# A change to a kernel

A Trainium2 kernel in raw Bass. Each change is traced through the code before it is run; then its result is given, and at the end why.

## The inputs

From the reference program:

~~~python
kernel_name = 'mk_conv_preact_d1_conv_nchw512_e91004'
_drawn_inputs = setup_inputs
def setup_inputs(seed: int = 0):
    np.random.seed(seed)
    _w = jnp.asarray
    def _rec_inputs():
        import jax
        import jax.numpy as jnp
        _gk = jax.random.key(seed)
        x = -7.109e-05 + 0.9999 * jax.random.normal(jax.random.fold_in(_gk, 1), (2, 512, 256, 256), jnp.float32)
        return x
    x = _rec_inputs()
    def _L0_conv_setup():
        import jax, jax.numpy as jnp
        import numpy as np
        B, C, H, W = (2, 512, 256, 256)
        EPS = 1e-05
        def _dwconv(x, k):
            return jax.lax.conv_general_dilated(x, k, window_strides=(1, 1), padding='VALID', dimension_numbers=('NCHW', 'OIHW', 'NCHW'), feature_group_count=x.shape[1])
        def _bn_relu(y, gamma, beta):
            m = jnp.mean(y, axis=(0, 2, 3), keepdims=True)
            v = jnp.var(y, axis=(0, 2, 3), keepdims=True)
            yn = (y - m) * jax.lax.rsqrt(v + EPS)
            return jax.nn.relu(yn * gamma.reshape(1, -1, 1, 1) + beta.reshape(1, -1, 1, 1))
        key = jax.random.key(seed)
        ks = jax.random.split(key, 11)
        inp = {'x': jax.random.normal(ks[0], (B, C, H, W), dtype=jnp.float32), 'w1': jax.random.normal(ks[1], (C, 1, H, 1), dtype=jnp.float32) * 0.05, 'w2': jax.random.normal(ks[2], (C, 1, 1, W), dtype=jnp.float32) * 0.05, 'g1': jax.random.uniform(ks[3], (C,), dtype=jnp.float32) + 0.5, 'b1': jax.random.normal(ks[4], (C,), dtype=jnp.float32) * 0.1, 'g2': jax.random.uniform(ks[5], (C,), dtype=jnp.float32) + 0.5, 'b2': jax.random.normal(ks[6], (C,), dtype=jnp.float32) * 0.1, 'lw1': jax.random.normal(ks[7], (2 * C, C), dtype=jnp.float32) * 0.02, 'lb1': jax.random.normal(ks[8], (2 * C,), dtype=jnp.float32) * 0.02, 'lw2': jax.random.normal(ks[9], (C, 2 * C), dtype=jnp.float32) * 0.02, 'lb2': jax.random.normal(ks[10], (C,), dtype=jnp.float32) * 0.02}
        return inp
    _L0_conv_all = _L0_conv_setup()
    _L0_conv_in = {k: v for k, v in _L0_conv_all.items() if k in ('w1', 'w2', 'g1', 'b1', 'g2', 'b2', 'lw1', 'lb1', 'lw2', 'lb2', )}
    del _L0_conv_all
    return {
        "x": x,
        "L0_conv_w1": _L0_conv_in["w1"],
        "L0_conv_w2": _L0_conv_in["w2"],
        "L0_conv_g1": _L0_conv_in["g1"],
        "L0_conv_b1": _L0_conv_in["b1"],
        "L0_conv_g2": _L0_conv_in["g2"],
        "L0_conv_b2": _L0_conv_in["b2"],
        "L0_conv_lw1": _L0_conv_in["lw1"],
        "L0_conv_lb1": _L0_conv_in["lb1"],
        "L0_conv_lw2": _L0_conv_in["lw2"],
        "L0_conv_lb2": _L0_conv_in["lb2"],
    }
def setup_inputs(seed=0):
    import zlib
    import numpy as np
    out = dict(_drawn_inputs(seed))
    spreads = {}
    factors = {'L0_conv_w1': 3.719,
     'L0_conv_w2': 181.262,
     'L0_conv_g1': 8.0,
     'L0_conv_b1': 17.115,
     'L0_conv_b2': 8.0,
     'L0_conv_lb1': 200.0,
     'L0_conv_lb2': 200.0,
     'L0_conv_g2': 8.0}
    for name, (base, spread) in spreads.items():
        noise = np.random.default_rng([zlib.crc32(name.encode()), seed]).standard_normal(out[name].shape)
        drawn = base * np.exp(spread * noise) if base else spread * noise
        out[name] = jnp.asarray(drawn.astype(out[name].dtype))
    for name, factor in factors.items():
        out[name] = (out[name] * factor).astype(out[name].dtype)
    return out
~~~

## The kernel

This version passes the check below. Parts that the changes do not touch are left out, as marked.

~~~python
import concourse.bass as bass
from concourse import mybir
from contextlib import ExitStack
P = 128
B, C, H, W = 2, 512, 256, 256
G = 32
CG = C // G
E = P // CG
JR = H // E
JH = JR // 2
UNITS = 2 * G
S = 9
HALF = JH * W
QG = 4
Q = G // QG
# ... lines 16 to 23 left out
DVE_ROWS = JH - POOL_ROWS
SET = 4
SETS = 4
LEFT = 32
FIRST = UNITS // 2
FG = G // 2
FQ = Q // 2
RING3 = 19
# ... lines 32 to 65 stand in the diff
    STORES[last_slot(_i)].append(("last", _i))
def landed(slot, key):
    return 16 * (LOADS[slot].index(key) + 1)
def written(slot, key):
    return 16 * (STORES[slot].index(key) + 1)
def conv_preact(nc, x, w1, w2, g1, b1, g2, b2, w2_rows, lw1, lb1, lw2, lb2, out):
# ... lines 72 to 75 left out
    AX = mybir.AxisListType
    x_v = x.rearrange("b (g c) (e j) w -> g (c e) b (j w)", c=CG, e=E)
    out_v = out.rearrange("b (g c) (e j) w -> g (c e) b (j w)", c=CG, e=E)
    with ExitStack() as ctx:
# ... lines 80 to 83 left out
        def sem(name):
            return ctx.enter_context(nc.semaphore(name))
        xs = sb("xs", [P, S, HALF])
        lw1_sb = xs[:, 3].rearrange("p (t o k) -> p t o k", t=CT, o=HT)
        lw2_sb = xs[:, 7].rearrange("p (o c) -> p o c", o=HT)
        taps = sb("taps", [P, 2, JR, 2 * CG])
# ... lines 90 to 107 left out
        row_mask = sb("row_mask", [P, 2])
# ... lines 109 to 121 left out
        y_part = sb("y_part", [P, 2, B * W])
        y_sum = sb("y_sum", [P, G, B])
        sq_sum = sb("sq_sum", [P, 2, G, B])
        nmean, var = sb("nmean", [P, QG * B + B]), sb("var", [P, QG * B + B])
        rstd_a = sb("rstd_a", [P, FQ, QG * B + B])
        nmr_a = sb("nmr_a", [P, FQ, QG * B + B])
        rstd_b = sb("rstd_b", [P, FG, 2 * B])
        nmr_b = sb("nmr_b", [P, FG, 2 * B])
# ... lines 130 to 141 left out
        prob_g = sb("prob_g", [P, G])
        scale = sb("scale", [P, B, G])
        shift = sb("shift", [P, B, G])
        ps_w2 = [pb("ps_w2_0"), pb("ps_w2_1")]
        ps_part = [pb("ps_part0"), pb("ps_part1")]
        ps_y1 = pb("ps_y1")
        ps_y2 = pb("ps_y2")
        ps_m = pb("ps_m")
        ps_l = pb("ps_l")
        x_loaded = [sem(f"x_loaded{s}") for s in range(S)]
        x_stored = [sem(f"x_stored{s}") for s in range(S)]
# ... lines 153 to 158 left out
        taps_ready = sem("taps_ready")
# ... lines 160 to 163 left out
        pe_read_x = sem("pe_read_x")
        rows_done = sem("rows_done")
        multiplied = sem("multiplied")
        added = sem("added")
        tree_done = sem("tree_done")
        squared = sem("squared")
        y2_done = sem("y2_done")
        part_copied = sem("part_copied")
        folded = sem("folded")
        y2_turned = sem("y2_turned")
        lw1_turned, lw1_copied = sem("lw1_turned"), sem("lw1_copied")
        mixed_ready, mixed_copied = sem("mixed_ready"), sem("mixed_copied")
        bias_done, bias_copied = sem("bias_done"), sem("bias_copied")
        moments_ready = sem("moments_ready")
        var_ready, rstd_ready = sem("var_ready"), sem("rstd_ready")
        off_ready, z_done = sem("off_ready"), sem("z_done")
        bn_ready, affine_ready, relu_done = sem("bn_ready"), sem("affine_ready"), sem("relu_done")
        dots_ready, logits_ready = sem("dots_ready"), sem("logits_ready")
        exp_asked, exp_done = sem("exp_asked"), sem("exp_done")
# ... lines 183 to 214 stand in the diff
                if n == 0 and s in (3, 7):
                    sp.wait_ge(mixed_copied, CT)
                    sp.wait_ge(bias_copied, 1)
                elif n:
                    before = LOADS[s][n - 1]
                    if before in STORES[s]:
                        sp.wait_ge(x_stored[s], written(s, before))
                    else:
                        free_of_statistics(before[1], before[2])
# ... lines 224 to 233 stand in the diff
            sp.dma_start(w1_sb[:], w1).then_inc(w1_loaded, 16)
            load(0, 1)
            load(1, 0)
            load(1, 1)
            sp.dma_start(w2_sb, w2).then_inc(w2_loaded, 16)
            for i, v in enumerate((g1, b1, g2, b2)):
                sp.dma_start(affine_in[:, i], v.unsqueeze(0).to_broadcast([GB, CG, G])).then_inc(small_loaded, 16)
            sp.dma_start(lb1_sb[:], lb1).then_inc(small_loaded, 16)
            sp.dma_start(bias[:], lb2).then_inc(small_loaded, 16)
            load(2, 0)
            load(2, 1)
            sp.dma_start(lw1_sb.rearrange("p (t b) o k -> p t b (o k)", b=B),
                         lw1.rearrange("(t p b) o -> p t b o", p=P, b=B)).then_inc(lw1_loaded, 16)
            sp.dma_start(lw2_sb, lw2.rearrange("(o p) c -> p o c", p=P)).then_inc(lw2_loaded, 16)
            for u in range(3, FIRST):
# ... lines 249 to 275 stand in the diff
        @block.gpsimd
        def _(pool):
            n = [0]
            def then_wait(ins):
                n[0] += 1
                ins.then_inc(pool_step, 1)
                pool.wait_ge(pool_step, n[0])
# ... lines 283 to 316 left out
            def tree_unit(u):
                g = u // 2
                for b in range(B):
# ... lines 320 to 328 left out
                    ).then_inc(multiplied, 1)
                for b in range(B):
                    pool.wait_ge(multiplied, 2 * u + b + 1)
# ... lines 332 to 339 left out
                for b in range(B):
                    pool.wait_ge(added, 4 * u + 2 + b + 1)
# ... lines 342 to 371 stand in the diff
                then_wait(nc.gpsimd.tensor_tensor(bn_rstd[:], bn_var[:], minus_half[:, 0:2], ALU.pow))
                if q:
                    pool.wait_ge(relu_done, 2 * q)
                then_wait(nc.gpsimd.tensor_tensor(bn_a[:], bn_rstd[:], affine[:, :, 0, q], ALU.mult))
                then_wait(nc.gpsimd.tensor_tensor(bn_m[:], bn_mv[:, :, 0], bn_a[:], ALU.mult))
# ... lines 377 to 393 left out
            for u in range(FIRST):
                tree_unit(u)
                setup(u)
                if u % 2 == 0 and u:
                    g = u // 2 + 1
                    pool.wait_ge(pe_read_x, 2 * (g - 1))
                    build(g)
                for q in range(FQ - 1):
                    if 2 * u == stage(q, 20):
                        group_factors(q)
                    if 2 * u == stage(q, 24):
                        channel_factors(q)
            group_factors(FQ - 1)
# ... lines 407 to 417 stand in the diff
            def spread_w2(g):
                if g >= 2:
                    pe.wait_ge(rows_done, SETS * 4 * (g - 1))
                    if g - 2 < FG:
                        pe.wait_ge(w2_copied, g - 1)
                nc.tensor.matmul(ps_w2[g % 2][:, 0:W], spread[:, g % GB, :], w2_c[:, g // GB, :],
                                 start=True, stop=True).then_inc(w2_ready, 1)
            def convolve(u):
                g, hf = u // 2, u % 2
                s = [slot_of(u, b) for b in range(B)]
                if hf == 0:
                    pe.wait_ge(taps_ready, g + 1)
                    if g >= 2:
                        pe.wait_ge(part_copied, 2 * (g - 1))
                for b in range(B):
                    pe.wait_ge(x_loaded[s[b]], landed(s[b], ("x", u, b)))
                for j in range(JH):
                    a = j % 4
# ... lines 436 to 441 stand in the diff
                q, a = g // QG, g % QG
                pe.wait_ge(part_copied, 2 * (g + 1))
                if a == 0 and q:
                    pe.wait_ge(z_done, 4 * q)
                    if q == FQ:
                        pe.wait_ge(prob_copied, 1)
                nc.tensor.matmul(ps_y1[32 * a:32 * a + 32, :], fold4[:], y_part[:, g % 2],
                                 start=True, stop=True).then_inc(folded, 1)
            def turn_rows(q):
                if q < FQ:
                    pe.wait_ge(y2_done, 2 * QG * (q + 1))
                else:
                    pe.wait_ge(rows_done, SETS * 4 * QG * (q + 1))
                if q:
                    pe.wait_ge(dots_ready, 2 * q)
                for e in range(E):
                    for a in range(QG):
                        last = nc.tensor.matmul(
                            ps_y2[32 * a:32 * a + 32, :].rearrange("p (b e j) -> p b e j", b=B, e=E)[:, :, e],
# ... lines 461 to 472 stand in the diff
                    pe.wait_ge(masks_summed, 1)
                    pe.wait_ge(filter_copied, 1)
# ... lines 475 to 494 stand in the diff
                    pe.wait_ge(lw1_copied, 2 * o)
                for t in range(CT):
                    last = nc.tensor.transpose(ps_m[:, t * P:(t + 1) * P], lw1_sb[:, t, o, :], ident[:])
                last.then_inc(lw1_turned, 1)
            def mix(t, os):
                if t and os[0] == 0:
                    pe.wait_ge(mixed_copied, t)
                for o in os:
                    last = nc.tensor.matmul(
                        ps_l[:], lw1_sb[:, t, o, :], lw2_sb[:, o, :], start=(o == 0), stop=(o == HT - 1))
                if os[-1] == HT - 1:
                    last.then_inc(mixed_ready, 1)
# ... lines 507 to 512 left out
            def add_logits(q):
                row, h = q // FQ, q % FQ // 2
                if q % FQ == 0:
                    pe.wait_ge(bias_copied, 1)
                    if row:
                        pe.wait_ge(exp_done, row)
                    nc.tensor.matmul(ps_l[0:1, :], one[:], bias[:], start=True, stop=False)
                pe.wait_ge(dots_ready, 2 * (q + 1))
                for b in range(B):
                    last = nc.tensor.matmul(ps_l[0:1, :], dots[:, q, b:b + 1], mixed[:, B * h + b, :],
                                            start=False, stop=(q % FQ == FQ - 1 and b == B - 1))
                if q % FQ == FQ - 1:
                    last.then_inc(logits_ready, 1)
            def spread_prob(row):
                pe.wait_ge(prob_ready, row + 1)
                for t in range(CT):
                    last = nc.tensor.matmul(ps_y1[:, t:t + 1], prob[:, t * P:(t + 1) * P], exp_sum[:],
                                            start=True, stop=True)
                last.then_inc(prob_turned, 1)
                pe.wait_ge(prob_copied, row + 1)
                nc.tensor.matmul(ps_m[:, 0:G], same[:], prob_m[:].rearrange("p l t -> p (l t)"),
                                 start=True, stop=True).then_inc(prob_spread, 1)
# ... lines 535 to 551 stand in the diff
                    pe.wait_ge(taps_summed, 1)
                    sums = tap_part[:].rearrange("p i (h d a) -> p i h d a", d=2, a=QG)
                    for d in range(2):
                        for a in range(QG):
                            last = nc.tensor.matmul(ps_m[32 * a:32 * a + 32, 8 * d:8 * d + 8], own2[:, d],
                                                    sums[:, :, :, d, a], start=True, stop=True)
                    last.then_inc(filter_sums, 1)
# ... lines 559 to 564 left out
                if 6 <= u <= 13:
                    if u == 6:
                        pe.wait_ge(lw2_loaded, 16)
                        pe.wait_ge(lw1_copied, 2 * HT)
# ... lines 569 to 589 stand in the diff
            def square(u, b):
# ... lines 591 to 597 stand in the diff
                act.wait_ge(w2_ready, g + 1)
                if g >= 2:
                    act.wait_ge(multiplied, 4 * (g - 1))
                nc.scalar.activation(w2_copy[:, g % 2], ps_w2[g % 2][:, 0:W], ACT.Identity
                                     ).then_inc(w2_copied, 1)
            def copy_parts(g):
                act.wait_ge(pe_read_x, 2 * (g + 1))
                if g >= 2:
                    act.wait_ge(folded, g - 1)
# ... lines 607 to 612 stand in the diff
                    nc.scalar.activation(
                        lw1_sb[:, :, o, :].rearrange("p t (a d c) -> p d t a c", d=2, a=QG)[:, d],
                        ps_m[:].rearrange("p (t d a c) -> p d t a c", t=CT, d=2, a=QG)[:, d], ACT.Identity
                    ).then_inc(lw1_copied, 1)
            def copy_mixed(t):
                act.wait_ge(mixed_ready, t + 1)
                nc.scalar.activation(mixed[:, t, :], ps_l[:], ACT.Identity).then_inc(mixed_copied, 1)
            def copy_bias():
# ... lines 621 to 628 stand in the diff
                if q:
                    act.wait_ge(dots_ready, 2 * q)
                if q == FQ:
                    act.wait_ge(prob_turned, 1)
                for i, y in enumerate((ps_y1, ps_y2)):
                    for b in range(B):
                        nc.scalar.activation(z[:, i, b * W:(b + 1) * W], y[:, b * W:(b + 1) * W], ACT.Identity,
                                             scale=r[:, b:b + 1], bias=off[:, i, b:b + 1]).then_inc(z_done, 1)
            def rectify(q):
                act.wait_ge(affine_ready, q + 1)
                for i, to in enumerate((z[:, 0], ps_y2[:])):
                    nc.scalar.activation(to, z[:, i], ACT.Relu, scale=bn_a[:, i:i + 1],
                                         bias=bn_b[:, i:i + 1]).then_inc(relu_done, 1)
# ... lines 642 to 645 left out
            def scaled_by_act(s, g, done, count):
                nc.scalar.activation(xs[:, s, :], xs[:, s, :], ACT.Identity,
                                     scale=scale[:, 0, g:g + 1], bias=shift[:, 0, g:g + 1]).then_inc(done, 1)
                act.wait_ge(done, count)
            def store(u, b, s):
                act.dma_start(out_v[u // 2, :, b, part_of(u)], xs[:, s, :]).then_inc(x_stored[s], 16)
            def rework(r):
                s = rework_slot(r)
# ... lines 654 to 662 stand in the diff
                    square(u, b)
                    if b == 0 and u % 2 == 0 and u:
                        copy_parts(u // 2 - 1)
                    if b == 0 and u % 2 and u // 2 + 1 < FG:
# ... lines 667 to 673 left out
                    for q in range(FQ - 1):
                        if 2 * u + b == stage(q, 23):
                            normalise(q)
                        if 2 * u + b == stage(q, 27):
                            rectify(q)
            copy_parts(FG - 1)
            normalise(FQ - 1)
            rectify(FQ - 1)
            exponential(0)
# ... lines 683 to 711 stand in the diff
                store(u, 1, last_slot(i))
        @block.vector
        def _(dve):
            n = [0]
            def then_wait(ins):
                n[0] += 1
                ins.then_inc(dve_step, 1)
                dve.wait_ge(dve_step, n[0])
            def setup(h):
                if h == 1:
                    dve.wait_ge(w1_loaded, 16)
                    dve.wait_ge(w2_loaded, 16)
                    for i, w in enumerate((w1_sb[:], w2_sb)):
                        last = nc.vector.tensor_reduce(tap_part[:, i], w, AX.X, ALU.add)
# ... lines 726 to 739 left out
            def multiply_rows(u, b):
# ... lines 741 to 749 left out
                rows = DVE_ROWS if u < FIRST else JH
                for first in range(0, rows, SET):
                    if sets[0] >= 2:
                        dve.wait_ge(rows_done, sets[0] - 1)
                    for j in range(first, min(first + SET, rows)):
                        row = (u % 2) * JH + j
                        last = nc.vector.scalar_tensor_tensor(
                            out=mul_junk[:, sets[0] % 2, j - first, :], in0=xs[:, s, j * W:(j + 1) * W], scalar=1.0, saturate=False,
                            in1=ps_w2[g % 2][:, 0:W], op0=ALU.mult, op1=ALU.mult,
                            accum_out=y2s[:, g % (2 * QG), b, row:row + 1])
                    last.then_inc(rows_done, 1)
                    sets[0] += 1
            def finish_rows(u):
                first = (u % 2) * JH + DVE_ROWS
                dve.wait_ge(tree_done, 2 * (u + 1))
# ... lines 765 to 774 stand in the diff
                then_wait(nc.vector.tensor_scalar(nmean[:, 0:width], ps_m[:, 0:width], -1.0, None, ALU.mult))
                then_wait(nc.vector.scalar_tensor_tensor(
                    out=var[:, 0:width], in0=ps_m[:, 0:width], scalar=1.0, in1=nmean[:, 0:width],
                    op0=ALU.mult, op1=ALU.mult))
                then_wait(nc.vector.tensor_tensor(ps_m[:, 64:64 + width], ps_m[:, width:2 * width], var[:, 0:width],
                                                  ALU.add))
                nc.vector.tensor_scalar(var[:, 0:width], ps_m[:, 64:64 + width], 0.0, EPS, ALU.max, ALU.add
                                        ).then_inc(var_ready, 1)
            def channel_moments(q):
                if q:
                    dve.wait_ge(affine_ready, q)
                for i in range(2):
                    dve.wait_ge(z_done, 4 * q + 2 * (i + 1))
                    last = nc.vector.bn_stats(bn_st[:, i], z[:, i])
                then_wait(last)
                for i in range(2):
                    last = nc.vector.bn_aggr(bn_mv[:, i], bn_st[:, i])
                last.then_inc(bn_ready, 1)
            def dot_products(q):
                dve.wait_ge(relu_done, 2 * (q + 1))
                for b in range(B):
                    nc.vector.scalar_tensor_tensor(
                        out=z[:, 1, b * W:(b + 1) * W], in0=z[:, 0, b * W:(b + 1) * W], scalar=1.0,
                        in1=ps_y2[:, b * W:(b + 1) * W], op0=ALU.mult, op1=ALU.mult,
                        accum_out=dots[:, q, b:b + 1]).then_inc(dots_ready, 1)
# ... lines 800 to 809 left out
            def coefficients_first_half(row):
# ... lines 811 to 813 left out
                for t in range(CT // 2):
                    nc.vector.tensor_tensor(views[0][:, t], facts[0][:, t], p_a[:, t], ALU.mult)
                    last = nc.vector.tensor_tensor(views[1][:, t], facts[1][:, t], p_a[:, t], ALU.mult)
                return last
            def coefficients_second_half(row):
                views = [t[:, row, FG:].rearrange("p (t l) -> p t l", l=GB) for t in (scale, shift)]
                facts = [t[:, :, row].rearrange("p (t l) -> p t l", l=GB) for t in (rstd_b, nmr_b)]
                nc.vector.tensor_tensor(views[0], facts[0], p_of_group[:, CT // 2:], ALU.mult)
                return nc.vector.tensor_tensor(views[1], facts[1], p_of_group[:, CT // 2:], ALU.mult)
            def scaled_by_dve(s, b, g):
# ... lines 824 to 837 stand in the diff
                    if b == 0 and u:
                        finish_rows(u - 1)
                    setup(2 * u + b)
                    for q in range(FQ - 1):
# ... lines 842 to 850 left out
            dot_products(FQ - 1)
            softmax(0)
            then_wait(coefficients_first_half(0))
            nc.vector.tensor_scalar(scale[:, 0, 0:FG], scale[:, 0, 0:FG], 1.0, None, ALU.add).then_inc(coefs_ready, 1)
# ... lines 855 to 881 stand in the diff
            then_wait(coefficients_second_half(1))
            then_wait(nc.vector.tensor_scalar(scale[:, 1], scale[:, 1], 1.0, None, ALU.add))
            for i, u in enumerate(LAST_ORDER):
                s = last_slot(i)
                if i >= HELD:
                    dve.wait_ge(x_loaded[s], landed(s, ("last", i)))
                scaled_by_dve(s, 1, u // 2).then_inc(scaled_last, 1)
def kernel(**inputs):
# ... lines 890 to 906 left out
    for name, v in laid.items():
        arrays[f"in_{name}"] = np.ascontiguousarray(v)
        args.append(nc.dram_tensor(f"in_{name}", v.shape, mybir.dt.from_np(v.dtype), kind="ExternalInput").ap())
# ... lines 910 to 913 left out
~~~

## The check

Each version is built for the chip and then run in the instruction-level simulator with its race detector on. The run must end, and the outputs must be finite and agree with the reference within bounds. A version can fail by a data race, a semaphore race, a deadlock, NaN or inf, wrong values, a read of memory that it has not written, or a refusal by the build. The simulator fills memory that was never written with NaN and refuses most reads of bytes that still belong to an earlier tile.

## Change 1, to the kernel above

~~~diff
--- before.py
+++ after.py
@@ -32,34 +32,39 @@
 KEPT = 4
 HELD = 5
 REWORK = FIRST - KEPT
-AHEAD = 3
-REWORK_AT = [u for u in range(FIRST + 1, UNITS - 4) if u not in (FIRST + 9, FIRST + 18)]
+REWORK_AT = list(range(FIRST + 1, UNITS - 6)) + [UNITS - 5, UNITS - 3]
+ACT_SCALES = G - 3
 LAST_ORDER = list(range(UNITS - HELD, UNITS)) + list(range(UNITS - HELD))
+def position(u, b):
+    return 2 * u + b if u < FIRST else 4 * (u // 2) + 2 * b + u % 2
+SEQUENCE = sorted(((u, b) for u in range(UNITS) for b in range(B)), key=lambda h: position(*h))
+def filters_before(u, b):
+    return u + 1 if u < FIRST else position(u, b) + 1 - FIRST
 def slot_of(u, b):
     if u < RING3:
         return u % 3 + 4 * b
     if u < FIRST:
         return u % 4 + 4 * b
     if b == 0:
-        return u % 4
-    return 8 if u == UNITS - 3 else 4 + u % 2 + 2 * (u >= UNITS - 2)
+        return (4, 5, 0, 1)[u % 4]
+    return {UNITS - 5: 2, UNITS - 2: 4, UNITS - 1: 5}.get(u, 6 + u % 2)
 def rework_slot(r):
-    return (8, 6, 7)[r % AHEAD]
+    return (8, 2, 3)[r % 3]
 def last_slot(i):
-    return (5, 4, 8, 6, 7, 0, 1, 2, 3)[i % S]
+    return (2, 6, 7, 4, 5, 3, 8, 0, 1)[i % S]
 LOADS = [[] for _ in range(S)]
 STORES = [[] for _ in range(S)]
-for _u in range(FIRST):
-    for _b in range(B):
-        LOADS[slot_of(_u, _b)].append(("x", _u, _b))
-for _u in range(FIRST, UNITS):
-    for _b in range(B):
-        LOADS[slot_of(_u, _b)].append(("x", _u, _b))
+for _u, _b in SEQUENCE[:2 * FIRST]:
+    LOADS[slot_of(_u, _b)].append(("x", _u, _b))
+for _u in range(FIRST - KEPT, FIRST):
+    STORES[slot_of(_u, 0)].append(("x", _u, 0))
 for _r in range(REWORK):
-    LOADS[rework_slot(_r)].insert(len(LOADS[rework_slot(_r)]) - 1, ("re", _r))
+    LOADS[rework_slot(_r)].append(("re", _r))
     STORES[rework_slot(_r)].append(("re", _r))
-for _u in range(FIRST - KEPT, UNITS):
-    STORES[slot_of(_u, 0)].append(("x", _u, 0))
+for _u, _b in SEQUENCE[2 * FIRST:]:
+    LOADS[slot_of(_u, _b)].append(("x", _u, _b))
+    if _b == 0:
+        STORES[slot_of(_u, 0)].append(("x", _u, 0))
 for _i in range(UNITS):
     if _i >= HELD:
         LOADS[last_slot(_i)].append(("last", _i))
@@ -183,32 +188,33 @@
         prob_ready, prob_turned, prob_copied, prob_spread, prob_taken = (
             sem(n) for n in ("prob_ready", "prob_turned", "prob_copied", "prob_spread", "prob_taken"))
         coefs_ready = sem("coefs_ready")
-        scaled_first, scaled_kept, reworked, scaled_last = (
-            sem(n) for n in ("scaled_first", "scaled_kept", "reworked", "scaled_last"))
+        scaled_kept = [sem("scaled_kept_dve"), sem("scaled_kept_act")]
+        scaled_first = [sem("scaled_first_dve"), sem("scaled_first_act")]
+        group_coefs, reworked, scaled_last = (sem(n) for n in ("group_coefs", "reworked", "scaled_last"))
         block = ctx.enter_context(nc.Block())
         def bc(ap, n):
             return ap.unsqueeze(len(ap.shape)).to_broadcast(list(ap.shape) + [n])
         def stage(q, n):
             return 16 * q + n
-        def batch_of(g):
-            return g // QG if g < FG else FQ + g - FG
-        def quad_of_batch(k):
-            if k < FQ:
-                return k
-            g = FG + k - FQ
-            if g == G - 1:
-                return Q - 1
-            return g // QG - 1 if g % QG == 0 and g > FG else None
+        def batch_of(g, b):
+            return g // QG if g < FG else FQ + 2 * (g - FG) + b
+        def group_of(k):
+            return (QG * k, None) if k < FQ else (FG + (k - FQ) // 2, (k - FQ) % 2)
+        def quad_of(k):
+            g, b = group_of(k)
+            return g // QG if k < FQ or (b and g % QG == QG - 1) else None
+        def width_of(k):
+            return QG * B + B if k < FQ else 1 if quad_of(k) is None else 1 + B
         def part_of(u):
             return slice((u % 2) * HALF, (u % 2 + 1) * HALF)
         @block.sync
         def _(sp):
             def free_of_statistics(u, b):
-                sp.wait_ge(rows_done, SETS * (2 * u + b + 1))
-                sp.wait_ge(squared, 2 * u + b + 1)
+                sp.wait_ge(rows_done, SETS * (position(u, b) + 1))
+                sp.wait_ge(squared, position(u, b) + 1)
                 if u < FIRST:
-                    sp.wait_ge(multiplied, 2 * u + b + 1)
-                sp.wait_ge(pe_read_x, u + 1)
+                    sp.wait_ge(multiplied, position(u, b) + 1)
+                sp.wait_ge(pe_read_x, filters_before(u, b))
             def load(u, b):
                 s = slot_of(u, b)
                 n = LOADS[s].index(("x", u, b))
@@ -224,10 +230,12 @@
                 sp.dma_start(xs[:, s, :], x_v[u // 2, :, b, part_of(u)]).then_inc(x_loaded[s], 16)
             def load_again(r):
                 s = rework_slot(r)
-                if r >= AHEAD:
-                    sp.wait_ge(x_stored[s], written(s, ("re", r - AHEAD)))
-                elif r:
-                    free_of_statistics(FIRST - 3 + r, 1)
+                n = LOADS[s].index(("re", r))
+                if n:
+                    before = LOADS[s][n - 1]
+                    if before[0] == "x":
+                        before = ("x", FIRST - KEPT + s, 0)
+                    sp.wait_ge(x_stored[s], written(s, before))
                 sp.dma_start(xs[:, s, :], x_v[r // 2, :, 0, part_of(r)]).then_inc(x_loaded[s], 16)
             sp.dma_start(w2_c[:], w2_rows.rearrange("(t p) w -> p t w", p=P)).then_inc(w2c_loaded, 16)
             load(0, 0)
@@ -249,27 +257,26 @@
                 for b in range(B):
                     load(u, b)
             load_again(0)
-            load(FIRST, 1)
-            load(FIRST + 1, 1)
-            load_again(1)
-            load_again(2)
+            for u, b in SEQUENCE[2 * FIRST:2 * FIRST + 4]:
+                load(u, b)
             for i in range(0, KEPT, 2):
                 u = FIRST - KEPT + i
-                sp.wait_ge(scaled_first, i // 2 + 1)
+                sp.wait_ge(scaled_kept[0], i // 2 + 1)
                 sp.dma_start(out_v[u // 2, :, 0, part_of(u)], xs[:, slot_of(u, 0), :]
                              ).then_inc(x_stored[slot_of(u, 0)], 16)
-            for u in range(FIRST, UNITS):
-                load(u, 0)
-                if u >= FIRST + 2:
-                    load(u, 1)
-                if u + 1 in REWORK_AT:
-                    load_again(AHEAD + REWORK_AT.index(u + 1))
+            load_again(1)
+            for g in range(FG + 1, G):
+                for b in range(B):
+                    for hf in range(2):
+                        load(2 * g + hf, b)
+                    if 2 * g + b in REWORK_AT:
+                        load_again(REWORK_AT.index(2 * g + b) + 1)
             for i in range(HELD, UNITS):
                 s, u = last_slot(i), LAST_ORDER[i]
-                if i < S:
-                    sp.wait_ge(x_stored[s], written(s, ("x", UNITS - S + i, 0)))
-                else:
-                    sp.wait_ge(x_stored[s], written(s, ("last", i - S)))
+                before = LOADS[s][LOADS[s].index(("last", i)) - 1]
+                if i >= S:
+                    before = ("last", i - S)
+                sp.wait_ge(x_stored[s], written(s, before))
                 sp.dma_start(xs[:, s, :], x_v[u // 2, :, 1, part_of(u)]).then_inc(x_loaded[s], 16)
             for s in range(S):
                 sp.wait_ge(x_stored[s], 16 * len(STORES[s]))
@@ -342,30 +349,25 @@
                     nc.gpsimd.tensor_tensor(tree[:, u % 2, b], prod[:, b, :, 0:32], prod[:, b, :, 32:64],
                                             ALU.add).then_inc(tree_done, 1)
             def group_factors(k):
-                q = quad_of_batch(k)
+                q, width = quad_of(k), width_of(k)
+                g, b = group_of(k)
                 if k < FQ:
-                    r, m, width = rstd_a[:, k], nmr_a[:, k], QG * B + B
+                    r, m = rstd_a[:, k], nmr_a[:, k]
                 else:
-                    r, m, width = rstd_b[:, k - FQ], nmr_b[:, k - FQ], (B if q is None else 2 * B)
+                    r, m = rstd_b[:, g - FG, b:], nmr_b[:, g - FG, b:]
                 pool.wait_ge(var_ready, k + 1)
                 def factors(cols):
                     then_wait(nc.gpsimd.tensor_tensor(r[:, cols], var[:, cols], minus_half[:, cols], ALU.pow))
                     return nc.gpsimd.tensor_tensor(m[:, cols], nmean[:, cols], r[:, cols], ALU.mult)
-                def offsets():
+                if q is not None:
+                    then_wait(factors(slice(width - B, width)))
                     if q:
                         pool.wait_ge(z_done, 4 * q)
                     nc.gpsimd.tensor_tensor(
                         off[:], m[:, width - B:width].unsqueeze(1).to_broadcast([P, 2, B]),
                         bc(tap_sum[:, q % 2, :, q // 2], B), ALU.mult).then_inc(off_ready, 1)
-                if k < FQ:
-                    then_wait(factors(slice(width - B, width)))
-                    offsets()
-                    factors(slice(0, width - B)).then_inc(rstd_ready, 1)
-                else:
-                    factors(slice(0, width)).then_inc(rstd_ready, 1)
-                    if q is not None:
-                        pool.wait_ge(rstd_ready, k + 1)
-                        offsets()
+                    width -= B
+                factors(slice(0, width)).then_inc(rstd_ready, 1)
             def channel_factors(q):
                 pool.wait_ge(bn_ready, q + 1)
                 then_wait(nc.gpsimd.tensor_tensor(bn_var[:], bn_mv[:, :, 1], eps[:], ALU.add))
@@ -407,11 +409,12 @@
             channel_factors(FQ - 1)
             for g in range(FG, G):
                 if g + 1 < G:
-                    pool.wait_ge(pe_read_x, 2 * g)
+                    pool.wait_ge(pe_read_x, filters_before(2 * g - 1, 1))
                     build(g + 1)
                 if g % QG == 2 and g // QG - 1 >= FQ:
                     channel_factors(g // QG - 1)
-                group_factors(batch_of(g))
+                for b in range(B):
+                    group_factors(batch_of(g, b))
             channel_factors(Q - 1)
         @block.tensor
         def _(pe):
@@ -436,6 +439,20 @@
                     last = nc.tensor.matmul(
                         ps_part[g % 2][32 * a:32 * a + 32, :], taps[:, g % 2, hf * JH + j, :],
                         xs[:, s[0]:s[1] + 1:s[1] - s[0], j * W:(j + 1) * W],
+                        start=(hf == 0 and j < 4), stop=(hf == 1 and j >= JH - 4))
+                last.then_inc(pe_read_x, 1)
+            def convolve_half(u, b):
+                g, hf, s = u // 2, u % 2, slot_of(u, b)
+                if hf == 0:
+                    if b == 0:
+                        pe.wait_ge(taps_ready, g + 1)
+                    pe.wait_ge(part_copied, 2 * g if g == FG else 2 * g - 1 + b)
+                pe.wait_ge(x_loaded[s], landed(s, ("x", u, b)))
+                for j in range(JH):
+                    a = j % 4
+                    last = nc.tensor.matmul(
+                        ps_part[b][32 * a:32 * a + 32, 0:W], taps[:, g % 2, hf * JH + j, :],
+                        xs[:, s, j * W:(j + 1) * W],
                         start=(hf == 0 and j < 4), stop=(hf == 1 and j >= JH - 4))
                 last.then_inc(pe_read_x, 1)
             def fold_parts(g):
@@ -461,12 +478,17 @@
                             sel[:, q % 2, e, :], y2s[:, (QG * q + a) % (2 * QG)], start=True, stop=True)
                 last.then_inc(y2_turned, 1)
             def moments(k):
-                q = quad_of_batch(k)
-                gs = slice(QG * k, QG * (k + 1)) if k < FQ else slice(FG + k - FQ, FG + k - FQ + 1)
-                n = B * (gs.stop - gs.start)
-                width = n if q is None else n + B
-                pe.wait_ge(squared, 4 * gs.stop)
-                pe.wait_ge(part_copied, 2 * gs.stop)
+                q, width = quad_of(k), width_of(k)
+                g, b = group_of(k)
+                if k < FQ:
+                    gs, bs, end = slice(g, g + QG), slice(0, B), g + QG
+                    pe.wait_ge(squared, 4 * end)
+                    pe.wait_ge(part_copied, 2 * end)
+                else:
+                    gs, bs = slice(g, g + 1), slice(b, b + 1)
+                    pe.wait_ge(squared, position(2 * g + 1, b) + 1)
+                    pe.wait_ge(part_copied, 2 * g + b + 1)
+                n = width if q is None else width - B
                 if k:
                     pe.wait_ge(var_ready, k)
                 if k == 0:
@@ -475,20 +497,20 @@
                     pe.wait_ge(lw1_copied, 2 * HT)
                 if k == FQ:
                     pe.wait_ge(prob_taken, 1)
-                d = (gs.start // QG) % 2
-                nc.tensor.matmul(ps_m[:, 0:n], row_mask[:, d:d + 1].to_broadcast([P, P]), y_sum[:, gs],
+                d = (g // QG) % 2
+                nc.tensor.matmul(ps_m[:, 0:n], row_mask[:, d:d + 1].to_broadcast([P, P]), y_sum[:, gs, bs],
                                  start=True, stop=True)
                 for hf in range(2):
                     last = nc.tensor.matmul(ps_m[:, width:width + n], share[:].to_broadcast([P, P]),
-                                            sq_sum[:, hf, gs], start=(hf == 0), stop=(hf == 1))
+                                            sq_sum[:, hf, gs, bs], start=(hf == 0), stop=(hf == 1))
                 if q is not None:
                     for a in range(QG):
-                        rows, g = slice(32 * a, 32 * a + 32), QG * q + a
+                        rows, ga = slice(32 * a, 32 * a + 32), QG * q + a
                         nc.tensor.matmul(ps_m[rows, n:width], row_mask[:, q % 2:q % 2 + 1].to_broadcast([P, 32]),
-                                         y_sum[:, g], start=True, stop=True)
+                                         y_sum[:, ga], start=True, stop=True)
                         for hf in range(2):
                             last = nc.tensor.matmul(ps_m[rows, width + n:2 * width], share[:].to_broadcast([P, 32]),
-                                                    sq_sum[:, hf, g], start=(hf == 0), stop=(hf == 1))
+                                                    sq_sum[:, hf, ga], start=(hf == 0), stop=(hf == 1))
                 last.then_inc(moments_ready, 1)
             def turn_lw1(o):
                 if o:
@@ -535,17 +557,17 @@
             def finish_row(row):
                 q = FQ * (row + 1) - 1
                 fold_parts(QG * (q + 1) - 1)
-                moments(batch_of(QG * (q + 1) - 1))
+                moments(batch_of(QG * (q + 1) - 1, 1))
                 turn_rows(q)
                 add_logits(q)
                 spread_prob(row)
             pe.wait_ge(w2c_loaded, 16)
             pe.wait_ge(masks_built, 1)
             spread_w2(0)
-            for u in range(UNITS):
+            for u in range(FIRST):
                 g, hf = u // 2, u % 2
                 convolve(u)
-                if hf == 0 and g + 1 < G:
+                if hf == 0:
                     spread_w2(g + 1)
                 if u == 1:
                     pe.wait_ge(masks_built, 2)
@@ -569,21 +591,36 @@
                     mix((u - 6) // 2, range(4 * ((u - 6) % 2), 4 * ((u - 6) % 2) + 4))
                 if u == 14:
                     biases()
-                if hf == 0 and g % QG == 3 and g >= 7 and g != FG + 3:
+                if hf == 0 and g % QG == 3 and g >= 7:
                     add_logits(g // QG - 1)
                 if hf == 0 and g % QG == 2:
                     fold_parts(g - 2)
                 if hf and g:
-                    if g % QG != 1 and g != FG:
+                    if g % QG != 1:
                         fold_parts(g - 1)
-                    if g >= FG and g < G - 1:
-                        moments(batch_of(g))
-                    if g % QG == 0 and g != FG:
+                    if g % QG == 0:
                         turn_rows(g // QG - 1)
-                        if g < FG:
-                            moments(batch_of(g - 1))
-                if u == FIRST - 1:
-                    finish_row(0)
+                        moments(batch_of(g - 1, 1))
+            finish_row(0)
+            for g in range(FG, G):
+                for b in range(B):
+                    for hf in range(2):
+                        convolve_half(2 * g + hf, b)
+                    if b == 0:
+                        if g + 1 < G:
+                            spread_w2(g + 1)
+                        if g % QG == 2:
+                            fold_parts(g - 2)
+                        moments(batch_of(g, 0))
+                        if g % QG == 3 and g > FG + 3:
+                            add_logits(g // QG - 1)
+                    else:
+                        if g % QG != 1 and g != FG:
+                            fold_parts(g - 1)
+                        if g < G - 1:
+                            moments(batch_of(g, 1))
+                        if g % QG == 0 and g != FG:
+                            turn_rows(g // QG - 1)
             finish_row(1)
         @block.scalar
         def _(act):
@@ -591,7 +628,7 @@
                 s = slot_of(u, b)
                 act.wait_ge(x_loaded[s], landed(s, ("x", u, b)))
                 if u or b:
-                    act.wait_ge(squared, 2 * u + b)
+                    act.wait_ge(squared, position(u, b))
                 nc.scalar.activation(sq_junk[:], xs[:, s, :], ACT.Square,
                                      accum_out=sq_sum[:, u % 2, u // 2, b:b + 1], saturate=False).then_inc(squared, 1)
             def copy_w2(g):
@@ -607,6 +644,12 @@
                 for b in range(B):
                     nc.scalar.activation(y_part[:, g % 2, b * W:(b + 1) * W], ps_part[g % 2][:, b * W:(b + 1) * W],
                                          ACT.Identity, accum_out=y_sum[:, g, b:b + 1]).then_inc(part_copied, 1)
+            def copy_part(g, b):
+                act.wait_ge(pe_read_x, filters_before(2 * g + 1, b))
+                if b == 0:
+                    act.wait_ge(folded, g - 1)
+                nc.scalar.activation(y_part[:, g % 2, b * W:(b + 1) * W], ps_part[b][:, 0:W],
+                                     ACT.Identity, accum_out=y_sum[:, g, b:b + 1]).then_inc(part_copied, 1)
             def copy_lw1(o):
                 act.wait_ge(lw1_turned, o + 1)
                 for d in range(2):
@@ -621,8 +664,7 @@
                 act.wait_ge(bias_done, 1)
                 nc.scalar.activation(bias[:], ps_l[0:1, :], ACT.Identity).then_inc(bias_copied, 1)
             def normalise(q):
-                r = rstd_a[:, q, QG * B:] if q < FQ else rstd_b[
-                    :, (QG * (q + 1) if q < Q - 1 else G - 1) - FG, B:2 * B]
+                r = rstd_a[:, q, QG * B:] if q < FQ else rstd_b[:, QG * (q + 1) - 1 - FG, B:2 * B]
                 act.wait_ge(off_ready, q + 1)
                 act.wait_ge(folded, QG * (q + 1))
                 act.wait_ge(y2_turned, q + 1)
@@ -654,9 +696,15 @@
                 act.wait_ge(x_loaded[s], landed(s, ("re", r)))
                 scaled_by_act(s, r // 2, reworked, r + 1)
                 store(r, 0, s)
-            def store_first(u):
-                act.wait_ge(scaled_first, u - FIRST + 1 + KEPT // 2)
-                store(u, 0, slot_of(u, 0))
+            def store_first(g):
+                act.wait_ge(scaled_first[0], 2 * (g - FG) + 1 if g < ACT_SCALES else ACT_SCALES - 2 * FG + g + 1)
+                store(2 * g, 0, slot_of(2 * g, 0))
+                if g < ACT_SCALES:
+                    act.wait_ge(scaled_first[0], 2 * (g - FG) + 2)
+                else:
+                    act.wait_ge(group_coefs, g - FG + 1)
+                    scaled_by_act(slot_of(2 * g + 1, 0), g, scaled_first[1], g - ACT_SCALES + 1)
+                store(2 * g + 1, 0, slot_of(2 * g + 1, 0))
             copy_w2(0)
             for u in range(FIRST):
                 for b in range(B):
@@ -683,29 +731,24 @@
             act.wait_ge(coefs_ready, 1)
             for i in range(1, KEPT, 2):
                 u = FIRST - KEPT + i
-                scaled_by_act(slot_of(u, 0), u // 2, scaled_kept, i // 2 + 1)
+                scaled_by_act(slot_of(u, 0), u // 2, scaled_kept[1], i // 2 + 1)
                 store(u, 0, slot_of(u, 0))
-            for r in range(AHEAD):
-                rework(r)
-            for u in range(FIRST, UNITS):
-                for b in range(B):
-                    square(u, b)
-                    if b == 0 and u % 2 == 0 and u > FIRST:
-                        store_first(u - 2)
-                        store_first(u - 1)
-                    if b == 0 and u in REWORK_AT:
-                        rework(AHEAD + REWORK_AT.index(u))
-                    if b and u % 2:
-                        copy_parts(u // 2)
-                    for q in range(FQ, Q - 1):
-                        if 2 * u + b == stage(q, 23):
-                            normalise(q)
-                        if 2 * u + b == stage(q, 27):
-                            rectify(q)
+            rework(0)
+            for u, b in SEQUENCE[2 * FIRST:]:
+                square(u, b)
+                if u % 2:
+                    copy_part(u // 2, b)
+                    if u - 1 + b in REWORK_AT:
+                        rework(REWORK_AT.index(u - 1 + b) + 1)
+                elif b:
+                    store_first(u // 2)
+                for q in range(FQ, Q - 1):
+                    if position(u, b) == stage(q, 23):
+                        normalise(q)
+                    if position(u, b) == stage(q, 27):
+                        rectify(q)
             normalise(Q - 1)
-            store_first(UNITS - 2)
             rectify(Q - 1)
-            store_first(UNITS - 1)
             exponential(1)
             for i, u in enumerate(LAST_ORDER):
                 act.wait_ge(scaled_last, i + 1)
@@ -765,10 +808,7 @@
                 nc.vector.tensor_reduce(y2s[:, u // 2 % (2 * QG), :, first:first + POOL_ROWS], tree[:, u % 2],
                                         AX.X, ALU.add).then_inc(y2_done, 1)
             def group_moments(k):
-                if k < FQ:
-                    width = QG * B + B
-                else:
-                    width = B if quad_of_batch(k) is None else 2 * B
+                width = width_of(k)
                 dve.wait_ge(moments_ready, k + 1)
                 if k:
                     dve.wait_ge(rstd_ready, k)
@@ -824,14 +864,15 @@
                 return nc.vector.tensor_scalar(xs[:, s, :], xs[:, s, :], scale[:, b, g:g + 1], shift[:, b, g:g + 1],
                                                ALU.mult, ALU.add)
             def coefficients_of_group(g):
-                dve.wait_ge(rstd_ready, batch_of(g) + 1)
+                dve.wait_ge(rstd_ready, batch_of(g, 0) + 1)
                 k = g - FG
                 nc.vector.tensor_scalar(scale[:, 0, g:g + 1], rstd_b[:, k, 0:1], prob_g[:, g:g + 1], 1.0,
                                         ALU.mult, ALU.add)
-                then_wait(nc.vector.tensor_scalar(shift[:, 0, g:g + 1], nmr_b[:, k, 0:1], prob_g[:, g:g + 1], None,
-                                                  ALU.mult))
+                nc.vector.tensor_scalar(shift[:, 0, g:g + 1], nmr_b[:, k, 0:1], prob_g[:, g:g + 1], None,
+                                        ALU.mult).then_inc(group_coefs, 1)
+                dve.wait_ge(group_coefs, k + 1)
             def scale_first(u):
-                scaled_by_dve(slot_of(u, 0), 0, u // 2).then_inc(scaled_first, 1)
+                scaled_by_dve(slot_of(u, 0), 0, u // 2).then_inc(scaled_first[0], 1)
             for u in range(FIRST):
                 for b in range(B):
                     multiply_rows(u, b)
@@ -855,27 +896,27 @@
             nc.vector.tensor_copy(prob_g[:].rearrange("p (t l) -> p t l", l=GB), p_of_group).then_inc(prob_taken, 1)
             dve.wait_ge(coefs_ready, 1)
             for i in range(0, KEPT, 2):
-                scale_first(FIRST - KEPT + i)
+                u = FIRST - KEPT + i
+                scaled_by_dve(slot_of(u, 0), 0, u // 2).then_inc(scaled_kept[0], 1)
             dve.wait_ge(prob_taken, 1)
-            for u in range(FIRST, UNITS):
-                for b in range(B):
-                    multiply_rows(u, b)
-                    if b and u % 2 and u < UNITS - 1:
-                        g = u // 2
-                        group_moments(batch_of(g))
-                        coefficients_of_group(g)
-                        scale_first(u - 1)
+            for u, b in SEQUENCE[2 * FIRST:]:
+                g = u // 2
+                multiply_rows(u, b)
+                if u % 2 == 0 and b == 0 and g > FG:
+                    group_moments(batch_of(g - 1, 1))
+                if u % 2 and b == 0:
+                    group_moments(batch_of(g, 0))
+                    coefficients_of_group(g)
+                    scale_first(u - 1)
+                    if g < ACT_SCALES:
                         scale_first(u)
-                    for q in range(FQ, Q - 1):
-                        if 2 * u + b == stage(q, 24):
-                            channel_moments(q)
-                        if 2 * u + b == stage(q, 28):
-                            dot_products(q)
-            group_moments(batch_of(G - 1))
-            coefficients_of_group(G - 1)
-            scale_first(UNITS - 2)
+                for q in range(FQ, Q - 1):
+                    if position(u, b) == stage(q, 24):
+                        channel_moments(q)
+                    if position(u, b) == stage(q, 28):
+                        dot_products(q)
+            group_moments(batch_of(G - 1, 1))
             channel_moments(Q - 1)
-            scale_first(UNITS - 1)
             dot_products(Q - 1)
             softmax(1)
             coefficients_first_half(1)
~~~

### Trace

1. The hunks, in order:
   - Constants: new `REWORK_AT`, `ACT_SCALES`=29, `position`, `SEQUENCE`, `filters_before`, slot maps, `LOADS`/`STORES` order.
   - Semaphores: `scaled_kept` and `scaled_first` become pairs, `group_coefs` is new; `batch_of`, `group_of`, `quad_of`, `width_of`; `free_of_statistics`.
   - SP: `load_again`, the load loop and the last-pass waits.
   - Pool: `group_factors` per batch; `build` waits.
   - PE: `convolve_half` into `ps_part[b]`; `moments`; split main loop.
   - ACT: `square` count, `copy_part`, `store_first(g)`, main loop.
   - DVE: `group_moments` width, `coefficients_of_group`, main loop.

2. Counts. FIRST=32, FG=16, REWORK=28. `REWORK_AT` is 33..57 (25 values) plus 59, 61: 27, and `rework(0)` makes 28. SP issues `load_again(1)` outside its loop, which begins at g=17; value 33 is g=16, b=1, so r=1 fits. ACT at (33,1) has u-1+b=33 and runs `rework(1)`. The counts agree.

3. Positions: (32,0)=64, (33,0)=65, (32,1)=66, (33,1)=67. `pe_read_x` is 32 after the first half, and `filters_before(33,0)`=34 is the second `convolve_half`. `SETS * (position+1)` suits DVE walking the same `SEQUENCE`. The end of group g falls at 4(g+1) in both orders, so `spread_w2` and `turn_rows` thresholds still cover whole groups.

4. Slots. Kept halves 28..31 (b=0) sit in 0..3; b=1 halves 28..31 in 4..7. (32,0),(33,0) take 4,5; (32,1),(33,1) take 6,7; (34,0),(35,0) take 0,1. Each b=1 predecessor goes through `free_of_statistics`; each b=0 predecessor through `x_stored`. For slot 6, (34,1) waits for (32,1): rows 4*67, squared 67, pe_read_x 35, which is exactly its filter. Slot 0 waits for the store of (28,0).

5. Could list order and issue order differ in slot 2? Its list is x30, re1, re4, ..., re25, (59,1), last0. r=25 is at 57 (g=28,b=1); (59,1) is loaded at g=29. The order matches. re1 waits for `written(2, ("x",30,0))`=16; re2 in slot 3 waits for x31. Slot 8 first holds re0 with n=0, so there is no earlier reader.

6. End of the load list: (62,1) in slot 4 waits for the store of (60,0), (63,1) in slot 5 for (61,0). Both stores are made by `store_first(30)` at ACT (60,1), before ACT needs the loads. `last_slot` 0..4 is 2,6,7,4,5, matching 59..63. i=5..8 wait for re26, re27, (62,0), (63,0), all in `STORES`; later ones wait for last(i-9).

7. PSUM of the convolution. g=16 waits `part_copied` 32 for both batches, so both banks are free. g=17, b=0 waits 33, b=1 waits 34, each the copy of its own bank. Four quadrants each start with j<4 at hf=0, one group per bank and quadrant, so a start clears no open sum (the Trainium skill, page PSUM, gives the clearing as bank by quadrant). ACT reads one bank while PE writes the other.

8. `y_part` reuse: `copy_part(18,0)` waits folded 17, so fold 16 must be issued before PE blocks on that copy. At g=18, b=0, PE issues `fold_parts(16)` and then `moments(batch_of(18,0))`. It does not block. g=19 needs fold 17 (g=18, b=1); g=20 needs fold 18 (g=19, b=1); g=22 needs fold 20, issued at g=22, b=0. Fold 20 waits z_done 20, from `normalise(4)` at position 87, ACT (43,1), whose needs `folded` 20 and `y2_turned` 5 come from PE at g=20, b=1. The cycle is open.

9. Moments. (16,0) is k=4, width 1; (19,1) is k=11, quad 4, width 3. Sums go in columns 0:1 and 1:3, squares in 3:4 and 4:6; DVE scratch starts at 64. `squared` and `part_copied` thresholds are 66 and 33 for (16,0). The shared `ps_m` is held by `var_ready` k, and the first reuse by `prob_taken`. N=1 outputs are already used in `spread_prob`. The last k is 35, quad 7.

10. Pool. For b=1, `rstd_b[:, g-FG, 1:]` with slice(1,3) writes columns 2:4, which `normalise` reads as B:2*B at index 3 for q=4; slice(0,1) writes column 1, the row-1 coefficient. The quadrant factors are waited before `off`. `var` is rewritten only after `rstd_ready` k. Pool at g=22 builds 23 before `channel_factors(4)`, so PE is fed; its `bn_ready` comes at DVE position 88, which depends only on Pool work of g=21.

11. Does DVE read column 1 of g=31 before it is ready? No printed DVE wait reaches `rstd_ready` 36 after the removal of `coefficients_of_group(G - 1)`'s later wait; the new one reaches 35. The path goes on: Pool issues that multiply, then `channel_factors(Q - 1)`, whose waits on own steps lead to `affine_ready` 8, `relu_done` 16, and DVE's `dot_products(Q - 1)`. The Trainium skill's TensorE page calls GPSIMD strict FIFO per Q7 core, and `channel_factors` completes across all cores after each has finished that multiply. Ordered.

12. Scaling in place. DVE scales (2g,0) and, for g<29, (2g+1,0) after `rstd_ready`, which follows `squared`, both filter halves and its own rows. For g=29 ACT waits scaled_first[0] 27 = 26+1, then `group_coefs` 14, scales slot of (59,0) and waits its own count 1. `group_coefs` sits on the shift write; the scale write precedes it on strict FIFO DVE. g=31 gives 29 and 16. DVE increments 26+3=29 in all.

13. Stage trips: `add_logits(4)` at g=23, b=0 needs dots 10, from DVE position 92, after `group_moments` of (22,1), already fed by PE. `add_logits(6)` falls at g=31 with position 124. `finish_row(1)` takes 7. Rework loads at position p wait for stores three reworks earlier; no ACT wait precedes its own supplier.

14. The left-out lines of `multiply_rows` hold its x, w2 and y2s waits; the printed lines give the same group order, with b=0, even u first. The riskiest new access is the overwrite of `ps_part[b]`, closed by `pe.wait_ge(part_copied, 2 * g if g == FG else 2 * g - 1 + b)`. No fault was met; the forecast is a pass.

Verdict before the run: it passes the check (chance of passing: 86 in 100).

### Result

The version passed the check. It also gave the right result on a Trainium2 chip.

## Why change 1 passed

A near version deadlocked:

~~~text
DeadlockException: Deadlock detected!
simulate(): machine quiescent with 18 timeline(s) still parked — deadlock:
  core 0 I-1566: parked on SemWait { wait: SyncWait { sync_type: semaphore, id: 151, ant_name: Some("var_ready"), wait_mode: sem_ge_imm, wait_value: Some(9), wait_reg: None }, receive_overhead_ns: 35 }
  core 0 I-3008: parked on SemWait { wait: SyncWait { sync_type: semaphore, id: 141, ant_name: Some("part_copied"), wait_mode: sem_ge_imm, wait_value: Some(37), wait_reg: None }, receive_overhead_ns: 12 }
[cut]
~~~

From that version to this one:

~~~diff
--- before.py
+++ after.py
@@ -610,9 +610,9 @@
                         if g + 1 < G:
                             spread_w2(g + 1)
+                        if g % QG == 2:
+                            fold_parts(g - 2)
                         moments(batch_of(g, 0))
                         if g % QG == 3 and g > FG + 3:
                             add_logits(g // QG - 1)
-                        if g % QG == 2:
-                            fold_parts(g - 2)
                     else:
                         if g % QG != 1 and g != FG:
~~~

The place that broke in the near version is `y_part` reuse at g=18. `copy_part(18, 0)` waits `act.wait_ge(folded, g - 1)`, that is 17. Groups 0 to 15 give 16, so `fold_parts(16)` must supply the seventeenth. PE issues that fold at g=18, b=0, and only then `moments(batch_of(g, 0))`, which waits `part_copied` at 2*18+0+1 = 37, the increment made by that same copy. With the fold first, PE does not block on that copy before supplying ACT.

The near version placed `fold_parts(g - 2)` after `moments`. PE then waited for `part_copied` 37, while the copy waited for `folded` 17 behind it. The message matches: I-3008 is parked on `part_copied` 37, likely the PE side. I-1566 is parked on `var_ready` 9, likely Pool in `group_factors` for k = 4+2*2 = 8, which follows from the stalled moments. The ACT wait is not among the uncut lines, so that leg comes from the code.

The rule comes from the code: one engine's queue must issue the fold before a wait that depends on it. This version passed the simulator and, separately, gave the right result on a chip. The near version on a chip: not run.

The trace in hindsight. The forecast was right. Step 8 decided it: it found that fold 16 must be issued before PE blocks on the copy, and read the order of `fold_parts(16)` and `moments(batch_of(18,0))`. Step 5 is false in "(59,1), last0": `LOADS` takes a "last" entry only for `_i >= HELD`, so last 0 stands in `STORES[2]` alone, and the entry after (59,1) in `LOADS[2]` is last 9. No wait changes by this. Step 13 is too broad in "wait for stores three reworks earlier": re1 and re2 wait for the stores of (30,0) and (31,0), as step 5 says. Step 14 rests partly on the left-out lines of `multiply_rows`. It calls the overwrite of `ps_part[b]` the riskiest access, whereas the near run shows the fold order to be a place that did break. The pass settles that doubt and the open end of step 13, "no ACT wait precedes its own supplier", for the simulator; the chip run gave the right result too.

To carry over. When a change splits a per-group step into per-batch steps and adds an earlier wait on one engine, check that the engine has already issued whatever the awaited copy itself waits for, at the first group where the buffer is reused.
